# A change to a kernel

A Trainium2 kernel in Tile for eight cores. Each change is traced through the code before it is run; then its result is given, and at the end why.

## The inputs

From the reference program:

~~~python
kernel_name = 'mk_macaron_d1_jaxref_r8_fc11b5'
_drawn_inputs = setup_float32
def setup_float32(seed: int=0):
    np.random.seed(seed)
    _w = jnp.asarray
    def _L0_attn_setup():
        import math
        import jax, jax.numpy as jnp
        import numpy as np
        EMBED_DIM = 128
        NUM_HEADS = 16
        HEAD_DIM = EMBED_DIM // NUM_HEADS
        def _xavier(key, fan_in, fan_out):
            lim = math.sqrt(6.0 / (fan_in + fan_out))
            return jax.random.uniform(key, (fan_out, fan_in), jnp.float32, -lim, lim)
        key = jax.random.key(0)
        kx, kq, kk, kv, ko = jax.random.split(key, 5)
        B, L = (4, 256)
        x = jax.random.normal(kx, (B, L, EMBED_DIM), jnp.float32)
        return {'x': x, 'wq': _xavier(kq, EMBED_DIM, EMBED_DIM), 'bq': jnp.zeros((EMBED_DIM,), jnp.float32), 'wk': _xavier(kk, EMBED_DIM, EMBED_DIM), 'bk': jnp.zeros((EMBED_DIM,), jnp.float32), 'wv': _xavier(kv, EMBED_DIM, EMBED_DIM), 'bv': jnp.zeros((EMBED_DIM,), jnp.float32), 'wo': _xavier(ko, EMBED_DIM, EMBED_DIM), 'bo': jnp.zeros((EMBED_DIM,), jnp.float32)}
    _L0_attn_in = _L0_attn_setup()
    def _L0_ffn_setup():
        import jax, jax.numpy as jnp
        import numpy as np
        EMB = 128
        FF = 4 * EMB
        def _ternary(w):
            scale = jnp.maximum(jnp.mean(jnp.abs(w)), 1e-08)
            w_t = jnp.clip(jnp.round(w / scale), -1.0, 1.0)
            return w + jax.lax.stop_gradient(w_t - w)
        key = jax.random.key(0)
        kx, k1, k2, kb1, kb2 = jax.random.split(key, 5)
        x = jax.random.normal(kx, (4, 256, EMB), dtype=jnp.float32)
        lim1 = 1.0 / np.sqrt(EMB)
        lim2 = 1.0 / np.sqrt(FF)
        W1 = jax.random.uniform(k1, (FF, EMB), jnp.float32, -lim1, lim1)
        b1 = jax.random.uniform(kb1, (FF,), jnp.float32, -lim1, lim1)
        W2 = jax.random.uniform(k2, (EMB, FF), jnp.float32, -lim2, lim2)
        b2 = jax.random.uniform(kb2, (EMB,), jnp.float32, -lim2, lim2)
        return {'x': x, 'W1': W1, 'b1': b1, 'W2': W2, 'b2': b2}
    _L0_ffn_in = _L0_ffn_setup()
    _d = {'L0_attn_x': _L0_attn_in['x'], 'L0_attn_wq': _L0_attn_in['wq'], 'L0_attn_bq': _L0_attn_in['bq'], 'L0_attn_wk': _L0_attn_in['wk'], 'L0_attn_bk': _L0_attn_in['bk'], 'L0_attn_wv': _L0_attn_in['wv'], 'L0_attn_bv': _L0_attn_in['bv'], 'L0_attn_wo': _L0_attn_in['wo'], 'L0_attn_bo': _L0_attn_in['bo'], 'L0_ffn_W1': _L0_ffn_in['W1'], 'L0_ffn_b1': _L0_ffn_in['b1'], 'L0_ffn_W2': _L0_ffn_in['W2'], 'L0_ffn_b2': _L0_ffn_in['b2']}
    _x0 = _d['L0_attn_x']
    _d['L0_attn_x'] = jax.random.normal(jax.random.fold_in(jax.random.key(0), 1), (16, 512, 128), dtype=_x0.dtype)
    del _x0
    return _d
def setup_float32(seed=0):
    import zlib
    import numpy as np
    out = dict(_drawn_inputs(seed))
    spreads = {'L0_attn_bq': (0.0, 0.8),
     'L0_attn_bk': (0.0, 2.0),
     'L0_attn_bv': (0.0, 0.8),
     'L0_attn_bo': (0.0, 2.0)}
    factors = {'L0_attn_wq': 8.0,
     'L0_attn_wk': 8.0,
     'L0_attn_wv': 8.0,
     'L0_attn_wo': 8.0,
     'L0_ffn_b1': 8.0,
     'L0_ffn_b2': 64.0}
    for name, (base, spread) in spreads.items():
        noise = np.random.default_rng([zlib.crc32(name.encode()), seed]).standard_normal(out[name].shape)
        drawn = base * np.exp(spread * noise) if base else spread * noise
        out[name] = jnp.asarray(drawn.astype(out[name].dtype))
    for name, factor in factors.items():
        out[name] = (out[name] * factor).astype(out[name].dtype)
    return out
def setup_inputs():
    return {k: jnp.asarray(v).astype(jnp.bfloat16) for k, v in setup_float32(0).items()}
~~~

## The kernel

This version passes the check below. Parts that the changes do not touch are left out, as marked.

~~~python
import concourse.bass as bass
import concourse.tile as tile
from concourse import mybir
from concourse.masks import make_identity
F32 = mybir.dt.float32
F16 = mybir.dt.float16
U32 = mybir.dt.uint32
I32 = mybir.dt.int32
U16 = mybir.dt.uint16
BF16 = mybir.dt.bfloat16
ALU = mybir.AluOpType
ACT = mybir.ActivationFunctionType
AX = mybir.AxisListType
MS = 64.0
SHIFT = 70.0
ZMAX = 1e33
def input_shard_spec():
    return {"L0_attn_x": (("core_a", "core_b", "hbm"), None, None)}
def kernel(tc, ins, outs):
    nc = tc.nc
    x, out = ins["L0_attn_x"], outs[0]
    NB = x.shape[0]
    E = mybir.EngineType
    with (
        tc.tile_pool(name="const", bufs=1) as cp,
        tc.tile_pool(name="work", bufs=2) as wp,
        tc.tile_pool(name="pp", bufs=7) as pp,
        tc.tile_pool(name="psS", bufs=2, space=bass.MemoryType.PSUM) as psS,
        tc.tile_pool(name="psM", bufs=3, space=bass.MemoryType.PSUM) as psM,
        tc.manual_schedule(engines={E.PE, E.Activation, E.DVE, E.Pool}),
    ):
        xin = [cp.tile([128, 4, 128], BF16, name=f"xin{b}") for b in range(NB)]
        xv = [x[b].rearrange("(p c) d -> p c d", c=4) for b in range(NB)]
        w1 = cp.tile([128, 4, 128], BF16, name="w1")
        w2 = cp.tile([128, 512], BF16, name="w2")
        wl = {n: cp.tile([128, 128], BF16, name=n) for n in ("wq", "wk", "wv", "wo")}
        b1b = cp.tile([128, 4], BF16, name="b1b")
        b2b = cp.tile([128, 128], BF16, name="b2b")
        bob = cp.tile([128, 128], BF16, name="bob")
        brow = cp.tile([1, 1, 128], BF16, name="brow")
        bvc = cp.tile([128, 1], BF16, name="bvc")
# ... lines 42 to 53 left out
        wz = cp.tile([128, 512], BF16, name="wz")
        nc.vector.memset(wz[:].bitcast(U32), 0)
        def warm(n):
            pw = psM.tile([128, 512], F32, tag="A", name="pw")
            for _ in range(n):
                nc.tensor.matmul(out=pw[:], lhsT=wz[:, 0:128], rhs=wz[:], start=True, stop=True)
        idb = cp.tile([128, 128], BF16, name="idb")
        make_identity(nc, idb[:])
        nhalf = cp.tile([128, 4], F32, name="nhalf")
        nc.gpsimd.memset(nhalf[:], -0.5)
        wqk = cp.tile([128, 2, 2, 8, 16], BF16, name="wqk")
        nc.vector.memset(wqk[:].rearrange("p a g j i -> p (a g j i)").bitcast(U32), 0)
        nmax = []
        for i in range(2):
            t = cp.tile([128, 2, 16, 16], BF16, name=f"nmax{i}")
            nc.vector.memset(t[:].rearrange("p a h i -> p (a h i)").bitcast(U32), 0)
            nmax.append(t)
        onesf = cp.tile([128, 128], F32, name="onesf")
        nc.vector.memset(onesf[:], 1.0 / 65536.0)
        c256 = cp.tile([128, 128], BF16, name="c256")
        nc.vector.memset(c256[:], 1.0 / 256.0)
        c128 = cp.tile([128, 128], BF16, name="c128")
        nc.vector.memset(c128[:], 1.0 / 128.0)
        browp = cp.tile([1, 3, 16, 16], F16, name="browp")
        nc.vector.memset(browp[:].rearrange("p a h i -> p (a h i)").bitcast(U32), 0)
        idh = cp.tile([128, 128], F16, name="idh")
        nc.gpsimd.tensor_copy(out=idh[:], in_=idb[:])
        vx = cp.tile([128, NB * 16, 4, 9], F16, name="vx")
        nc.gpsimd.memset(vx[:, :, :, 8:9], 1.0)
        kt = []
        for b in range(NB):
            t = cp.tile([128, 4, 16, 16], F16, name=f"kt{b}")
            nc.gpsimd.memset(t[:].rearrange("p c h i -> p (c h i)").bitcast(U32), 0)
            kt.append(t)
        negm = cp.tile([128, 1], F16, name="negm")
        nc.gpsimd.memset(negm[:], -1.0 / 512.0)
        def stats(st, xs, c):
            nc.vector.bn_stats(out=st[:, c, :], in_=xs[:, c, :])
        def rstd(mv, st, rs, c0, n):
            for c in range(c0, c0 + n):
                nc.vector.bn_aggr(out=mv[:, c, :], in_=st[:, c, :])
            nc.gpsimd.tensor_scalar(out=rs[:, c0 : c0 + n], in0=mv[:, c0 : c0 + n, 1], scalar1=1.0, scalar2=1e-5, op0=ALU.mult, op1=ALU.add)
            nc.gpsimd.tensor_tensor(out=rs[:, c0 : c0 + n], in0=rs[:, c0 : c0 + n], in1=nhalf[:, :n], op=ALU.pow)
        def ln_tiles(n, tag):
            return [wp.tile([128, n, k] if k else [128, n], F32, tag=f"{tag}{nm}", name=nm) for nm, k in (("st", 6), ("mv", 2), ("rs", 0))]
        def ln_stats(xs, n, tag):
            st, mv, rs = ln_tiles(n, tag)
            for c0 in range(0, n, 2):
                stats(st, xs, c0)
                stats(st, xs, c0 + 1)
                rstd(mv, st, rs, c0, 2)
            return mv, rs
        def normalize(xs, n, tag, mv, rs, eng):
            xn = wp.tile([128, n, 128], F16, tag=tag + "xn", name="xn")
            for c in range(n):
                eng.tensor_scalar(out=xn[:, c, :], in0=xs[:, c, :], scalar1=mv[:, c, 0:1], scalar2=rs[:, c : c + 1],
                                  op0=ALU.subtract, op1=ALU.mult)
            return xn
        def turn(xn, n):
            ptt = psM.tile([128, n, 128], F16, tag="A", name="ptt")
            for c in range(n):
                nc.tensor.transpose(ptt[:, c, :], xn[:, c, :], idh[:])
            return ptt
        def ln_apply(xs, n, tag, mv, rs, xT=None):
            ptt = turn(normalize(xs, n, tag, mv, rs, nc.vector), n)
            if xT is None:
                xT = cp.tile([128, n, 128], F16, name=tag + "xT")
            nc.vector.tensor_copy(out=xT[:], in_=ptt[:])
            return xT
        def hidden(xT, n, tag):
            hs = wp.tile([128, 4, n, 128], F16, tag=tag + "h", name="hs")
            per = 1 if n == 4 else 2
            for c0 in range(0, 4, per):
                ph = psS.tile([128, per, n * 128], F32, tag="S", name="ph")
                for c in range(c0, c0 + per):
                    nc.tensor.matmul(out=ph[:, c - c0, :], lhsT=w1T[:, c, :], rhs=xT.rearrange("p n t -> p (n t)"), start=True, stop=True)
                for c in range(c0, c0 + per):
                    nc.scalar.activation(out=hs[:, c].rearrange("p n t -> p (n t)"), in_=ph[:, c - c0, :], func=ACT.Gelu, bias=b1f[:, c : c + 1])
                yield hs
        def all_of(gen):
            r = None
            for r in gen:
                pass
            return r
        def project_out(hs, n, py, resid):
            nc.tensor.matmul(out=py[:], lhsT=c256[:], rhs=b2b[:].unsqueeze(1).to_broadcast([128, n, 128]), start=True, stop=False)
            if resid is not None:
                nc.tensor.matmul(out=py[:], lhsT=idb[:], rhs=resid, start=False, stop=False)
            yield
            for c in range(4):
                for t in range(n):
                    nc.tensor.matmul(out=py[:, t, :], lhsT=hs[:, c, t, :], rhs=w2T[:, c, :], start=False, stop=(c == 3 and t == n - 1))
                yield
        wsum = cp.tile([128, 2], F32, name="wsum")
        thr = cp.tile([128, 2], F32, name="thr")
        nthr = cp.tile([128, 2], F32, name="nthr")
        def tern_sum(w, i, name):
            junk = cp.tile([128, 512], BF16, name=name + "j")
            nc.scalar.activation(out=junk[:], in_=w, func=ACT.Abs, accum_out=wsum[:, i : i + 1])
            pm = psM.tile([128, 512], F32, tag="A", name="pm")
            nc.tensor.matmul(out=pm[:, 0:1], lhsT=onesf[:], rhs=wsum[:, i : i + 1], start=True, stop=True)
            return pm
        def tern_cut(w, i, val, name, pm, between=None):
            nc.vector.tensor_scalar(out=thr[:, i : i + 1], in0=pm[:, 0:1], scalar1=1e-8, scalar2=0.5, op0=ALU.max, op1=ALU.mult)
            nc.vector.tensor_scalar(out=nthr[:, i : i + 1], in0=thr[:, i : i + 1], scalar1=-1.0, scalar2=None, op0=ALU.mult)
            pos = cp.tile([128, 512], BF16, name=name + "p")
            nc.vector.tensor_scalar(out=pos[:], in0=w, scalar1=thr[:, i : i + 1], scalar2=val, op0=ALU.is_gt, op1=ALU.mult)
            if between is not None:
                between()
            neg = cp.tile([128, 512], BF16, name=name + "n")
            nc.vector.tensor_scalar(out=neg[:], in0=w, scalar1=nthr[:, i : i + 1], scalar2=val, op0=ALU.is_lt, op1=ALU.mult)
            t = cp.tile([128, 512], BF16, name=name + "t")
            nc.vector.tensor_tensor(out=t[:], in0=pos[:], in1=neg[:], op=ALU.subtract)
            return t
# ... lines 168 to 174 left out
        b1f = cp.tile([128, 4], F32, name="b1f")
        nc.gpsimd.tensor_copy(out=b1f[:], in_=b1b[:])
        xn0 = wp.tile([128, 4, 128], F16, tag="l10xn", name="xn")
        nmr = cp.tile([128, 4], F32, name="nmr")
        def apply0(c0):
            nc.vector.scalar_tensor_tensor(out=nmr[:, c0 : c0 + 2], in0=mv0[:, c0 : c0 + 2, 0], scalar=-1.0, in1=rs0[:, c0 : c0 + 2], op0=ALU.mult, op1=ALU.mult)
            for c in range(c0, c0 + 2):
                nc.scalar.activation(out=xn0[:, c, :], in_=xin[0][:, c, :], func=ACT.Identity, scale=rs0[:, c : c + 1], bias=nmr[:, c : c + 1])
# ... lines 183 to 189 left out
        w1T = cp.tile([128, 4, 128], F16, name="w1T")
        pt = psM.tile([128, 4, 128], BF16, tag="A", name="pt1")
# ... lines 192 to 194 left out
        ptt = turn(xn0, 4)
        xT1 = [cp.tile([128, 4, 128], F16, name=f"l1{b}xT") for b in range(NB)]
# ... lines 197 to 200 left out
        py0 = psM.tile([128, 4, 128], F32, tag="po", bufs=1, name="py0")
# ... lines 202 to 205 left out
        w2T = cp.tile([128, 4, 128], F16, name="w2T")
        pt = psM.tile([128, 4, 128], BF16, tag="A", name="pt2")
# ... lines 208 to 211 left out
        ptt = turn(xn1, 4)
# ... lines 213 to 216 left out
        for _ in range(3):
# ... lines 218 to 221 left out
        pt = psM.tile([128, 4, 128], BF16, tag="A", name="pt3")
        for i, n in enumerate(("wq", "wk", "wv", "wo")):
            nc.tensor.transpose(pt[:, i, :], wl[n][:], idb[:])
        ids = cp.tile([128, 128], BF16, name="ids")
        nc.gpsimd.tensor_scalar(out=ids[:], in0=idb[:], scalar1=1.0 / MS, scalar2=0.0, op0=ALU.mult, op1=ALU.add)
        one1 = cp.tile([1, 1], F16, name="one1")
# ... lines 228 to 232 left out
        pb = psM.tile([128, 512], F32, tag="A", name="pb")
# ... lines 234 to 238 left out
        mv, rs = ln_stats(py0, 4, "l20")
# ... lines 240 to 245 left out
        wkvo = cp.tile([128, 3, 128], BF16, name="wkvo")
        nc.vector.tensor_copy(out=wkvo[:], in_=pt[:, 1:4, :])
        bqk = cp.tile([128, 6], F32, name="bqk")
        nc.vector.tensor_copy(out=bqk[:], in_=pb[:, 0:6])
        mask = cp.tile([128, 8], F32, name="mask")
        nc.vector.tensor_reduce(out=mask[:], in_=idb[:].rearrange("p (j i) -> p j i", j=8), axis=AX.X, op=ALU.add)
        bvb = cp.tile([128, 128], BF16, name="bvb")
        nc.gpsimd.tensor_copy(out=bvb[:], in_=bvc[:].to_broadcast([128, 128]))
        nc.scalar.preload_act_table_set("exp_and_others")
        py1 = psM.tile([128, 4, 128], F32, tag="A", name="py1")
        all_of(project_out(hs1, 4, py1, xin[1][:]))
        xn = normalize(py0, 4, "l20", mv, rs, nc.vector)
        x1 = [cp.tile([128, 4, 128], F32, name=f"x1_{b}") for b in range(NB)]
        nc.scalar.copy(out=x1[0][:], in_=py0[:])
        kT = [cp.tile([128, 2, 512], F16, name=f"k{b}") for b in range(NB)]
        kBD = cp.tile([128, NB * 16, 512], F16, name="kBD")
        kS = cp.tile([128, NB * 16, 128], F16, name="kS")
        qA = cp.tile([128, NB * 2, 512], F16, name="qA")
        xTs = [cp.tile([128, 4, 128], F16, name=f"xT2{b}") for b in range(NB)]
        xTc = [cp.tile([128, 4, 128], F16, name=f"xTc{b}") for b in range(NB)]
        def center(b, xn):
            pm = psM.tile([128, 512], F32, tag="A", name="pmean")
            for c in range(4):
                nc.tensor.matmul(out=pm[:, 0:1], lhsT=xn[:, c, :], rhs=negm[:], start=(c == 0), stop=(c == 3))
            nxb = wp.tile([128, 1], F32, tag="nxb", name="nxb")
            nc.vector.tensor_copy(out=nxb[:], in_=pm[:, 0:1])
            return nxb
        def project(b, i, g, on_act):
            dst = (qA[:, 2 * b + g, :], kT[b][:, g, :])[i]
            src = (xTs, xTc)[i][b]
            pq = psM.tile([128, 512], F32, tag="A", name="pq")
            nc.tensor.matmul(out=pq[:], lhsT=wqk[:, i, g].rearrange("p j i -> p (j i)"),
                             rhs=src[:].rearrange("p n t -> p (n t)"), start=True, stop=True)
            bias = bqk[:, i * 2 + g : i * 2 + g + 1]
            if on_act is None:
                nc.vector.tensor_scalar(out=dst[:, 0:256], in0=pq[:, 0:256], scalar1=bias, scalar2=None, op0=ALU.add)
                nc.scalar.activation(out=dst[:, 256:512], in_=pq[:, 256:512], func=ACT.Identity, bias=bias)
            elif on_act:
                nc.scalar.activation(out=dst, in_=pq[:], func=ACT.Identity, bias=bias)
            else:
                nc.vector.tensor_scalar(out=dst, in0=pq[:], scalar1=bias, scalar2=None, op0=ALU.add)
        def spread(b, h, eng):
            eng.tensor_scalar(out=kBD[:, 16 * b + h, :], in0=kT[b][:, h // 8, :], scalar1=mask[:, h % 8 : h % 8 + 1], scalar2=0.0, op0=ALU.mult, op1=ALU.add)
        def key_rows(b, on_act):
            pk = psM.tile([128, 4, 128], F32, tag="A", name="pk")
            for c in range(4):
                nc.tensor.matmul(out=pk[:, c, :], lhsT=xTc[b][:, c, :], rhs=wkvo[:, 0, :], start=True, stop=True)
            sq = wp.tile([128, 4, 16, 8], F32, tag="sq", name="sq")
            src = pk[:].rearrange("p c (h i) -> p c h i", h=16)
            if on_act:
                nc.scalar.activation(out=sq[:].rearrange("p c h i -> p c (h i)"), in_=pk[:], func=ACT.Square)
                nc.scalar.copy(out=kt[b][:].rearrange("p c h i -> p (c h) i")[:, :, 0:8], in_=pk[:].rearrange("p c (h i) -> p (c h) i", h=16))
            else:
                nc.vector.tensor_copy(out=kt[b][:, :, :, 0:8], in_=src)
                nc.gpsimd.tensor_tensor(out=sq[:], in0=kt[b][:, :, :, 0:8], in1=kt[b][:, :, :, 0:8], op=ALU.mult)
            return sq
        def select(b, sq):
            k = kt[b]
            n = wp.tile([128, 4, 16], F32, tag="n", name="n")
            nc.vector.tensor_reduce(out=n[:], in_=sq[:], axis=AX.X, op=ALU.add)
            yield
            m = wp.tile([128, 2, 16], U16, tag="m", name="m")
            nc.vector.tensor_tensor(out=m[:], in0=n[:, 2:4], in1=n[:, 0:2], op=ALU.is_gt)
            n2 = wp.tile([128, 2, 16], F32, tag="n2", name="n2")
            nc.vector.tensor_tensor(out=n2[:], in0=n[:, 2:4], in1=n[:, 0:2], op=ALU.max)
            nc.vector.copy_predicated(out=k[:, 0:2, :, 0:8], mask=m[:].unsqueeze(3).to_broadcast([128, 2, 16, 8]), data=k[:, 2:4, :, 0:8])
            yield
            m2 = wp.tile([128, 16], U16, tag="m2", name="m2")
            nc.vector.tensor_tensor(out=m2[:], in0=n2[:, 1], in1=n2[:, 0], op=ALU.is_gt)
            nc.vector.copy_predicated(out=k[:, 0, :, 0:8], mask=m2[:].unsqueeze(2).to_broadcast([128, 16, 8]), data=k[:, 1, :, 0:8])
            yield
            ptt = psM.tile([128, 2, 128], F16, tag="A", name="pks")
            for g in range(2):
                nc.tensor.transpose(ptt[:, g, :], k[:, 0, 8 * g : 8 * g + 8, :].rearrange("p j i -> p (j i)"), idh[:])
            ks = wp.tile([128, 2, 128], F16, tag="ks", name="ks")
            nc.vector.tensor_copy(out=ks[:], in_=ptt[:])
            return ks
        def spread_s(b, ks, h, eng):
            eng.tensor_scalar(out=kS[:, 16 * b + h, :], in0=ks[:, h // 8, :], scalar1=mask[:, h % 8 : h % 8 + 1], scalar2=0.0, op0=ALU.mult, op1=ALU.add)
        def values(b, on_act):
            pv = psM.tile([128, 4, 128], F32, tag="A", name="pv")
            for c in range(4):
                nc.tensor.matmul(out=pv[:, c, :], lhsT=xTs[b][:, c, :], rhs=wkvo[:, 1, :], start=True, stop=True)
            for c in range(4):
                src = pv[:, c].rearrange("p (h i) -> p h i", h=16)
                dst = vx[:, 16 * b : 16 * b + 16, c, 0:8]
                if on_act:
                    nc.scalar.copy(out=dst, in_=src)
                else:
                    nc.vector.tensor_copy(out=dst, in_=src)
        units = [(0, 0, 2), (0, 2, 2), (1, 0, 2), (1, 2, 1), (1, 3, 1)]
        LAST = units[-1]
        items = [(u, tuple(range(h, h + 2 // u[2]))) for u in units for h in range(0, 16, 2 // u[2])]
        qBt, pos_, Ps = {}, {}, {}
        x2 = {u: cp.tile([128, u[2], 128], F32, name=f"x2{i}") for i, u in enumerate(units)}
        xT3t = [cp.tile([128, 4, 128], F16, name=f"xT3{b}") for b in range(NB)]
        xT3 = {(b, c0, n): xT3t[b][:, c0 : c0 + n, :] for b, c0, n in units}
        zmax = cp.tile([128, len(units)], F32, name="zmax")
        def search(u, h, w):
            b, c0, n = u
            nm = nmax[units.index(u) % 2]
            for qc in range(n):
                c = c0 + qc
                pa = psM.tile([128, w, 128], F32, tag="A", name="pa")
                nc.tensor.matmul(out=pa[:], lhsT=qA[:, 2 * b + h // 8, c * 128 : c * 128 + 128], rhs=kS[:, 16 * b + h : 16 * b + h + w, :], start=True, stop=True)
                nc.vector.tensor_reduce(out=nm[:, qc, h : h + w, 8], in_=pa[:], axis=AX.X, op=ALU.max, negate=True)
        def shifted(u, g, heads):
            b, c0, n = u
            nm = nmax[units.index(u) % 2]
            pq = psM.tile([128, n * 128], F32, tag="A", name="pqB")
            for qc in range(n):
                nc.tensor.matmul(out=pq[:, qc * 128 : qc * 128 + 128], lhsT=nm[:, qc, 8 * g : 8 * g + 8, :].rearrange("p j i -> p (j i)"),
                                 rhs=ids[:], start=True, stop=True)
            t = wp.tile([128, n * 128], F16, tag="qB", bufs=4, name="qB")
            nc.vector.scalar_tensor_tensor(out=t[:], in0=pq[:], scalar=bqk[:, 4 + g : 5 + g], in1=qA[:, 2 * b + g, c0 * 128 : (c0 + n) * 128],
                                           op0=ALU.add, op1=ALU.add)
            for h in heads:
                qBt[u, h] = t
        def scores(u, hs_):
            b, c0, n = u
            s = psS.tile([128, len(hs_), 4, n * 128], F32, tag="S", name="s")
            for i, h in enumerate(hs_):
                for kc in range(4):
                    nc.tensor.matmul(out=s[:, i, kc, :], lhsT=kBD[:, 16 * b + h, kc * 128 : kc * 128 + 128], rhs=qBt[u, h][:], start=True, stop=True)
            P = pp.tile([128, len(hs_), 4, n * 128], BF16, tag="P", name="P")
            nc.scalar.activation(out=P[:], in_=s[:], func=ACT.Exp)
            for i, h in enumerate(hs_):
                Ps[u, h] = P[:, i]
        def weigh(u, hs_):
            b, c0, n = u
            if hs_[0] == 0:
                pos_[u] = psM.tile([128, n, 16, 9], F32, tag="po", bufs=1, name="po")
            for h in hs_:
                for qc in range(n):
                    for kc in range(4):
                        nc.tensor.matmul(out=pos_[u][:, qc, h, :], lhsT=Ps[u, h][:, kc, qc * 128 : qc * 128 + 128],
                                         rhs=vx[:, 16 * b + h, kc, :], start=(kc == 0), stop=(kc == 3))
        def finish(u, po, check, eng):
            b, c0, n = u
            i = units.index(u)
            rz = wp.tile([128, n, 16], F32, tag="rz", name="rz")
            nc.vector.reciprocal(out=rz[:], in_=po[:, :, :, 8])
            on = wp.tile([128, n, 16, 8], F16, tag="on", name="on")
            nc.vector.tensor_tensor(out=on[:], in0=po[:, :, :, 0:8], in1=rz[:].unsqueeze(3).to_broadcast([128, n, 16, 8]), op=ALU.mult)
            if check:
                nc.vector.tensor_reduce(out=zmax[:, i : i + 1], in_=po[:, :, :, 8], axis=AX.XY, op=ALU.max)
            yield
            pz = psM.tile([128, n, 128], F32, tag="A", name="pz")
            nc.tensor.matmul(out=pz[:], lhsT=c128[:], rhs=bob[:].unsqueeze(1).to_broadcast([128, n, 128]), start=True, stop=False)
            nc.tensor.matmul(out=pz[:], lhsT=bvb[:], rhs=wkvo[:, 2, :].unsqueeze(1).to_broadcast([128, n, 128]), start=False, stop=False)
            ptt = psM.tile([128, n, 128], F16, tag="A", name="pot")
            for qc in range(n):
                nc.tensor.transpose(ptt[:, qc, :], on[:, qc].rearrange("p h i -> p (h i)"), idh[:])
            oT = wp.tile([128, n, 128], F16, tag="oT", name="oT")
            nc.vector.tensor_copy(out=oT[:], in_=ptt[:])
            yield
            for qc in range(n):
                nc.tensor.matmul(out=pz[:, qc, :], lhsT=oT[:, qc, :], rhs=wkvo[:, 2, :], start=False, stop=(qc == n - 1))
            nc.vector.tensor_tensor(out=x2[u][:], in0=pz[:], in1=x1[b][:, c0 : c0 + n, :], op=ALU.add)
            yield
            st, mv, rs = ln_tiles(n, "l3")
            for c in range(n):
                stats(st, x2[u], c)
            rstd(mv, st, rs, 0, n)
            yield
            xn = normalize(x2[u], n, "l3", mv, rs, eng)
            if eng is nc.gpsimd:
                yield
                yield
            yield
            ptt = turn(xn, n)
            nc.vector.tensor_copy(out=xT3[u], in_=ptt[:])
        def prepare(b):
            st, mv, rs = ln_tiles(4, f"l2{b}")
            for c in range(4):
                stats(st, x1[b], c)
                if c % 2:
                    yield
            rstd(mv, st, rs, 0, 4)
            yield
            yield
            xn = normalize(x1[b], 4, f"l2{b}", mv, rs, nc.gpsimd)
            for _ in range(5):
                yield
            ptt = turn(xn, 4)
            yield
            nxb = center(b, xn)
            nc.vector.tensor_copy(out=xTs[b][:], in_=ptt[:])
            yield
            nc.vector.tensor_scalar(out=xTc[b][:], in0=xTs[b][:], scalar1=nxb[:, 0:1], scalar2=None, op0=ALU.add)
            yield
            sq = key_rows(b, False)
            yield
            project(b, 1, 0, True)
            yield
            yield
            t = select(b, sq)
            for _ in range(3):
                next(t)
                yield
            try:
                next(t)
            except StopIteration as e:
                ks = e.value
            project(b, 0, 0, True)
            for h in range(8):
                spread_s(b, ks, h, nc.gpsimd)
            yield
            project(b, 1, 1, True)
            for h in range(8, 16):
                spread_s(b, ks, h, nc.gpsimd)
            yield
            project(b, 0, 1, True)
            yield
            for h in range(16):
                spread(b, h, nc.gpsimd)
            values(b, False)
        nm2 = cp.tile([128, 4, 8, 16], BF16, name="nm2")
        nc.gpsimd.memset(nm2[:].rearrange("p c h i -> p (c h i)").bitcast(U32), 0)
        def redo(us):
            pall = cp.tile([128, NB * 16, 4, 9], F32, name="pall")
            qs = cp.tile([128, 512], F16, name="qs")
            qc_ = cp.tile([128, 512], F16, name="qc_")
            kc_ = cp.tile([128, 512], F16, name="kc_")
            vc = cp.tile([128, 4, 9], F16, name="vc")
            mx = cp.tile([128, 4], BF16, name="mx")
            Pr = cp.tile([128, 4, 512], BF16, name="Pr")
            bs = sorted({u[0] for u in us})
            with tc.For_i(2 * bs[0], 2 * bs[-1] + 2, 1) as bg:
                nc.vector.tensor_copy(out=qc_[:], in_=qA[:, bass.ds(bg, 1), :].rearrange("p o k -> p (o k)"))
                with tc.For_i(0, 8, 1) as j:
                    nc.vector.tensor_copy(out=kc_[:], in_=kBD[:, bass.ds(bg * 8 + j, 1), :].rearrange("p o k -> p (o k)"))
                    for qc in range(4):
                        pa = psM.tile([128, 512], F32, tag="A", name="ra")
                        nc.tensor.matmul(out=pa[:], lhsT=qc_[:, qc * 128 : qc * 128 + 128], rhs=kc_[:], start=True, stop=True)
                        nc.vector.tensor_reduce(out=mx[:, qc : qc + 1], in_=pa[:], axis=AX.X, op=ALU.max, negate=True)
                    nc.vector.tensor_copy(out=nm2[:, :, bass.ds(j, 1), 8], in_=mx[:].unsqueeze(2))
                pq = psM.tile([128, 512], F32, tag="A", name="rqB")
                for qc in range(4):
                    nc.tensor.matmul(out=pq[:, qc * 128 : qc * 128 + 128], lhsT=nm2[:, qc].rearrange("p j i -> p (j i)"),
                                     rhs=ids[:], start=True, stop=True)
                nc.vector.tensor_tensor(out=qs[:], in0=pq[:], in1=qc_[:], op=ALU.add)
                with tc.For_i(0, 8, 1) as j:
                    nc.vector.tensor_copy(out=kc_[:], in_=kBD[:, bass.ds(bg * 8 + j, 1), :].rearrange("p o k -> p (o k)"))
                    nc.vector.tensor_copy(out=vc[:], in_=vx[:, bass.ds(bg * 8 + j, 1), :, :].rearrange("p o c i -> p (o c) i"))
                    for half in range(2):
                        s = psS.tile([128, 2, 512], F32, tag="S", name="rs")
                        for i in range(2):
                            kc = half * 2 + i
                            nc.tensor.matmul(out=s[:, i, :], lhsT=kc_[:, kc * 128 : kc * 128 + 128], rhs=qs[:], start=True, stop=True)
                        nc.scalar.activation(out=Pr[:, half * 2 : half * 2 + 2, :], in_=s[:], func=ACT.Exp)
                    po = psM.tile([128, 4, 9], F32, tag="A", name="rpo")
                    for qc in range(4):
                        for kc in range(4):
                            nc.tensor.matmul(out=po[:, qc, :], lhsT=Pr[:, kc, qc * 128 : qc * 128 + 128], rhs=vc[:, kc, :],
                                             start=(kc == 0), stop=(kc == 3))
                    nc.vector.tensor_copy(out=pall[:, bass.ds(bg * 8 + j, 1), :, :].rearrange("p o c i -> p (o c) i"), in_=po[:])
            for b, c0, n in us:
                all_of(finish((b, c0, n), pall[:, 16 * b : 16 * b + 16, c0 : c0 + n, :].rearrange("p h c i -> p c h i"), False, nc.vector))
        def flagged(i, n):
            big = wp.tile([128, n], F32, tag=f"big{i}", name="big")
            nc.vector.tensor_scalar(out=big[:], in0=zmax[:, i : i + n], scalar1=ZMAX, scalar2=None, op0=ALU.is_gt)
            pf = psM.tile([128, 512], F32, tag="A", name="pf")
            nc.tensor.matmul(out=pf[0:1, 0:n], lhsT=one_col[:], rhs=big[:], start=True, stop=True)
            flag = wp.tile([1, 1], I32, tag=f"flag{i}", name="flag")
            nc.vector.tensor_reduce(out=flag[:], in_=pf[0:1, 0:n], axis=AX.X, op=ALU.max)
            return flag
        def guard(flag, us):
            v = nc.values_load(flag[0:1, 0:1], skip_runtime_bounds_check_because="only compared with zero")
            with tc.If(v > 0, preferred_fallthrough_block=False):
                redo(us)
        one_col = cp.tile([128, 1], F32, name="one_col")
        nc.gpsimd.memset(one_col[:], 1.0)
        ptt = turn(xn, 4)
        nxb = center(0, xn)
        warm(2)
        nc.vector.tensor_copy(out=xTs[0][:], in_=ptt[:])
        nc.vector.tensor_scalar(out=xTc[0][:], in0=xTs[0][:], scalar1=nxb[:, 0:1], scalar2=None, op0=ALU.add)
        project(0, 0, 0, None)
        sq = key_rows(0, True)
        project(0, 1, 0, True)
        warm(4)
        sel = select(0, sq)
        next(sel)
        next(sel)
        next(sel)
        try:
            next(sel)
        except StopIteration as e:
            ks = e.value
        for h in range(2):
            spread_s(0, ks, h, nc.vector)
        plan = []
        blocks = [(units[0], range(8, 16))]
        blocks += [(u, range(g * 8, g * 8 + 8)) for u in units[1:] for g in range(2)]
        due = None
        for u, hs_ in blocks:
            if u == units[2] and due is not None:
                plan.append(due)
                due = None
            for h in hs_[::4]:
                plan.append((search, (u, h, 4), 2 * u[2]))
                if due is not None:
                    plan.append(due)
                    due = None
            due = (shifted, (u, hs_[0] // 8, hs_), 0)
        plan.append(due)
        nxt = 8
        def ahead():
            nonlocal nxt
            fn, args, n = plan.pop(0)
            fn(*args)
            nxt += n
        def target(k):
            return min(64 if k > 24 else 32, k + 14) if k > 5 else 8 + 2 * k
        search(units[0], 0, 2)
        spread(0, 0, nc.vector)
        spread(0, 1, nc.vector)
        shifted(units[0], 0, (0, 1))
        for h in range(2, 8):
            spread_s(0, ks, h, nc.vector)
        spread(0, 2, nc.vector)
        spread(0, 3, nc.vector)
        for h in range(4, 8):
            spread(0, h, nc.gpsimd)
        nc.scalar.copy(out=x1[1][:], in_=py1[:])
        start = {
            0: [lambda: search(units[0], 2, 2), lambda: shifted(units[0], 0, (2, 3)), lambda: project(0, 1, 1, True)],
            1: [lambda: search(units[0], 4, 4), lambda: project(0, 0, 1, False), lambda: values(0, True)],
            2: [lambda: shifted(units[0], 0, range(4, 8))],
        }
        background = [prepare(1)]
        last_bg = None
        ov = out.rearrange("(r b) (p c) d -> b p r c d", b=NB, c=4)
        def send(b, c0, n, py, us):
            m = cp.tile([128, n, 128], BF16, name=f"mine{b}{c0}")
            for u in us:
                part = slice(u[1] - c0, u[1] - c0 + u[2])
                nc.vector.tensor_tensor(out=m[:, part, :], in0=py[:, part, :], in1=x2[u][:], op=ALU.add)
            every = cp.tile([128, 8, n * 128], BF16, name=f"every{b}{c0}")
            with tc.collective(replica_groups=[list(range(8))], shared_outs=[every[:]], sems=1) as cc:
                (recv,) = cc.sems
                cc.remote_dma_broadcast_einops(every[:], m[:].rearrange("p n d -> p (n d)"), remote_sem=recv, repeat="R p f -> S p R f")
                cc.wait_inc(recv, 16, acquire=[every[:]])
            nc.sync.dma_start(out=ov[b][:, :, c0 : c0 + n, :], in_=every[:].rearrange("p r (c d) -> p r c d", c=n))
        def second():
            flag = flagged(0, 3)
            yield
            yield
            guard(flag, units[:3])
            yield
            nc.scalar.preload_act_table_set("gelu_and_others")
            hs = all_of(hidden(xT3t[0][:], 4, "f"))
            hs2 = all_of(hidden(xT3[units[2]], 2, "f2"))
            nc.scalar.preload_act_table_set("exp_and_others")
            yield
            py = psM.tile([128, 4, 128], F32, tag="A", name="py")
            all_of(project_out(hs, 4, py, None))
            send(0, 0, 4, py, units[:2])
            yield
            py = psM.tile([128, 2, 128], F32, tag="A", name="py")
            all_of(project_out(hs2, 2, py, None))
            send(1, 0, 2, py, units[2:3])
        waiting = []
        hold = 0
        for k, (u, h) in enumerate(items):
            scores(u, h)
            waiting.append((u, h))
            for f in start.get(k, ()):
                f()
            if k == 0:
                for h in range(8, 16):
                    spread_s(0, ks, h, nc.gpsimd)
                for h in range(8, 16):
                    spread(0, h, nc.gpsimd)
            while k > 1 and plan and (nxt < target(k) or (plan[0][2] == 0 and nxt <= target(k))):
                ahead()
            for i, t in enumerate(background[:2]):
                if i and t is last_bg:
                    break
                try:
                    next(t)
                except StopIteration:
                    background.remove(t)
            if hold:
                hold -= 1
                continue
            for _ in range(2):
                if len(waiting) > 2:
                    pu, ph = waiting.pop(0)
                    weigh(pu, ph)
                    if ph[-1] == 15:
                        t = finish(pu, pos_[pu], True, nc.vector if pu == units[3] else nc.gpsimd)
                        next(t)
                        background.insert(0, t)
                        if pu == units[2]:
                            last_bg = second()
                            background.append(last_bg)
                        hold = 2
                        break
        for t in background:
            all_of(t)
        guard(flagged(3, 1), units[3:4])
        for pu, ph in waiting:
            weigh(pu, ph)
        nc.scalar.preload_act_table_set("gelu_and_others")
        t = finish(LAST, pos_[LAST], True, nc.vector)
        next(t)
        next(t)
        flag = flagged(4, 1)
        next(t)
        hs = all_of(hidden(xT3[units[3]], 1, "f3"))
        all_of(t)
        py = psM.tile([128, 1, 128], F32, tag="A", name="py")
        all_of(project_out(hs, 1, py, None))
        send(1, 2, 1, py, units[3:4])
        guard(flag, [LAST])
        hs = all_of(hidden(xT3[LAST], 1, "f3"))
        py = psM.tile([128, 1, 128], F32, tag="A", name="py")
        all_of(project_out(hs, 1, py, None))
        send(1, 3, 1, py, [LAST])
~~~

## The check

Each version is built for the chip and then run in the instruction-level simulator with its race detector on. The run must end, and the outputs must be finite and agree with the reference within bounds. A version can fail by a data race, a semaphore race, a deadlock, NaN or inf, wrong values, a read of memory that it has not written, or a refusal by the build. The simulator fills memory that was never written with NaN and refuses most reads of bytes that still belong to an earlier tile. Tile gives a tile its slot at its first write; tiles of one tag take their slots in the order in which the code first writes them, while other ready work may be reordered; a deadlock over slots is found when the kernel is built. The race detector takes semaphore waits and drains, with what follows from them, as order. Queue order serves between TensorE's matmuls and transposes, except in the row-tile case below; on another engine it does not order a compute instruction's write after an earlier compute instruction's read, whatever the distance. It also counts as data races, when nothing orders them, two engines on one PSUM bank and 32-partition quadrant, reads included; two matmuls from different row tiles of one tiling mode into one bank and quadrant; and two Pool instructions in which different Q7 cores both read or both write the same 16 partitions, the cores being counted from each operand's start partition. A wait on an engine's compute instruction covers its earlier compute instructions. Most reads of SBUF or PSUM bytes last written under another tensor's name are refused, padding included.

## Change 1, to the kernel above

~~~diff
--- before.py
+++ after.py
@@ -92,7 +92,7 @@
         def rstd(mv, st, rs, c0, n):
             for c in range(c0, c0 + n):
                 nc.vector.bn_aggr(out=mv[:, c, :], in_=st[:, c, :])
-            nc.gpsimd.tensor_scalar(out=rs[:, c0 : c0 + n], in0=mv[:, c0 : c0 + n, 1], scalar1=1.0, scalar2=1e-5, op0=ALU.mult, op1=ALU.add)
+            nc.vector.tensor_scalar(out=rs[:, c0 : c0 + n], in0=mv[:, c0 : c0 + n, 1], scalar1=1e-5, scalar2=None, op0=ALU.add)
             nc.gpsimd.tensor_tensor(out=rs[:, c0 : c0 + n], in0=rs[:, c0 : c0 + n], in1=nhalf[:, :n], op=ALU.pow)
         def ln_tiles(n, tag):
             return [wp.tile([128, n, k] if k else [128, n], F32, tag=f"{tag}{nm}", name=nm) for nm, k in (("st", 6), ("mv", 2), ("rs", 0))]
@@ -297,7 +297,7 @@
                 nc.scalar.copy(out=kt[b][:].rearrange("p c h i -> p (c h) i")[:, :, 0:8], in_=pk[:].rearrange("p c (h i) -> p (c h) i", h=16))
             else:
                 nc.vector.tensor_copy(out=kt[b][:, :, :, 0:8], in_=src)
-                nc.gpsimd.tensor_tensor(out=sq[:], in0=kt[b][:, :, :, 0:8], in1=kt[b][:, :, :, 0:8], op=ALU.mult)
+                nc.vector.tensor_tensor(out=sq[:], in0=kt[b][:, :, :, 0:8], in1=kt[b][:, :, :, 0:8], op=ALU.mult)
             return sq
         def select(b, sq):
             k = kt[b]
@@ -380,7 +380,7 @@
                     for kc in range(4):
                         nc.tensor.matmul(out=pos_[u][:, qc, h, :], lhsT=Ps[u, h][:, kc, qc * 128 : qc * 128 + 128],
                                          rhs=vx[:, 16 * b + h, kc, :], start=(kc == 0), stop=(kc == 3))
-        def finish(u, po, check, eng):
+        def finish(u, po, check, lnt=None):
             b, c0, n = u
             i = units.index(u)
             rz = wp.tile([128, n, 16], F32, tag="rz", name="rz")
@@ -402,18 +402,17 @@
             for qc in range(n):
                 nc.tensor.matmul(out=pz[:, qc, :], lhsT=oT[:, qc, :], rhs=wkvo[:, 2, :], start=False, stop=(qc == n - 1))
             nc.vector.tensor_tensor(out=x2[u][:], in0=pz[:], in1=x1[b][:, c0 : c0 + n, :], op=ALU.add)
-            yield
-            st, mv, rs = ln_tiles(n, "l3")
+            st, mv, rs = lnt or ln_tiles(n, "l3")
             for c in range(n):
                 stats(st, x2[u], c)
             rstd(mv, st, rs, 0, n)
             yield
-            xn = normalize(x2[u], n, "l3", mv, rs, eng)
-            if eng is nc.gpsimd:
+            if lnt is None:
                 yield
-                yield
-            yield
-            ptt = turn(xn, n)
+                apply3(u, mv, rs)
+        def apply3(u, mv, rs):
+            n = u[2]
+            ptt = turn(normalize(x2[u], n, "l3", mv, rs, nc.vector), n)
             nc.vector.tensor_copy(out=xT3[u], in_=ptt[:])
         def prepare(b):
             st, mv, rs = ln_tiles(4, f"l2{b}")
@@ -428,41 +427,58 @@
             for _ in range(5):
                 yield
             ptt = turn(xn, 4)
-            yield
             nxb = center(b, xn)
             nc.vector.tensor_copy(out=xTs[b][:], in_=ptt[:])
-            yield
             nc.vector.tensor_scalar(out=xTc[b][:], in0=xTs[b][:], scalar1=nxb[:, 0:1], scalar2=None, op0=ALU.add)
             yield
             sq = key_rows(b, False)
             yield
-            project(b, 1, 0, True)
-            yield
-            yield
+            project(b, 1, 0, False)
+            later = list(range(16))
+            def key():
+                if later:
+                    spread(b, later.pop(0), nc.gpsimd)
             t = select(b, sq)
             for _ in range(3):
                 next(t)
+                key()
                 yield
+            project(b, 1, 1, False)
+            key()
+            yield
             try:
                 next(t)
             except StopIteration as e:
                 ks = e.value
-            project(b, 0, 0, True)
-            for h in range(8):
-                spread_s(b, ks, h, nc.gpsimd)
-            yield
-            project(b, 1, 1, True)
-            for h in range(8, 16):
-                spread_s(b, ks, h, nc.gpsimd)
-            yield
-            project(b, 0, 1, True)
-            yield
-            for h in range(16):
-                spread(b, h, nc.gpsimd)
+            key()
+            yield
+            project(b, 0, 0, False)
+            for h in range(4):
+                spread_s(b, ks, h, nc.vector)
+            key()
+            yield
+            for h in range(4, 8):
+                spread_s(b, ks, h, nc.vector)
+            key()
+            yield
+            project(b, 0, 1, False)
+            key()
+            yield
+            for h in range(8, 12):
+                spread_s(b, ks, h, nc.vector)
+            key()
+            yield
+            for h in range(12, 16):
+                spread_s(b, ks, h, nc.vector)
+            key()
+            yield
             values(b, False)
+            while later:
+                key()
+                yield
         nm2 = cp.tile([128, 4, 8, 16], BF16, name="nm2")
         nc.gpsimd.memset(nm2[:].rearrange("p c h i -> p (c h i)").bitcast(U32), 0)
-        def redo(us):
+        def redo(us, lnt):
             pall = cp.tile([128, NB * 16, 4, 9], F32, name="pall")
             qs = cp.tile([128, 512], F16, name="qs")
             qc_ = cp.tile([128, 512], F16, name="qc_")
@@ -501,7 +517,7 @@
                                              start=(kc == 0), stop=(kc == 3))
                     nc.vector.tensor_copy(out=pall[:, bass.ds(bg * 8 + j, 1), :, :].rearrange("p o c i -> p (o c) i"), in_=po[:])
             for b, c0, n in us:
-                all_of(finish((b, c0, n), pall[:, 16 * b : 16 * b + 16, c0 : c0 + n, :].rearrange("p h c i -> p c h i"), False, nc.vector))
+                all_of(finish((b, c0, n), pall[:, 16 * b : 16 * b + 16, c0 : c0 + n, :].rearrange("p h c i -> p c h i"), False, lnt))
         def flagged(i, n):
             big = wp.tile([128, n], F32, tag=f"big{i}", name="big")
             nc.vector.tensor_scalar(out=big[:], in0=zmax[:, i : i + n], scalar1=ZMAX, scalar2=None, op0=ALU.is_gt)
@@ -510,10 +526,11 @@
             flag = wp.tile([1, 1], I32, tag=f"flag{i}", name="flag")
             nc.vector.tensor_reduce(out=flag[:], in_=pf[0:1, 0:n], axis=AX.X, op=ALU.max)
             return flag
-        def guard(flag, us):
+        def guard(flag, us, table, lnt=None):
             v = nc.values_load(flag[0:1, 0:1], skip_runtime_bounds_check_because="only compared with zero")
             with tc.If(v > 0, preferred_fallthrough_block=False):
-                redo(us)
+                redo(us, lnt)
+                nc.scalar.preload_act_table_set(table)
         one_col = cp.tile([128, 1], F32, name="one_col")
         nc.gpsimd.memset(one_col[:], 1.0)
         ptt = turn(xn, 4)
@@ -521,19 +538,22 @@
         warm(2)
         nc.vector.tensor_copy(out=xTs[0][:], in_=ptt[:])
         nc.vector.tensor_scalar(out=xTc[0][:], in0=xTs[0][:], scalar1=nxb[:, 0:1], scalar2=None, op0=ALU.add)
+        sq = key_rows(0, True)
         project(0, 0, 0, None)
-        sq = key_rows(0, True)
         project(0, 1, 0, True)
         warm(4)
         sel = select(0, sq)
         next(sel)
         next(sel)
         next(sel)
+        spread(0, 0, nc.vector)
+        spread(0, 1, nc.vector)
         try:
             next(sel)
         except StopIteration as e:
             ks = e.value
-        for h in range(2):
+        warm(2)
+        for h in range(4):
             spread_s(0, ks, h, nc.vector)
         plan = []
         blocks = [(units[0], range(8, 16))]
@@ -557,25 +577,21 @@
             fn(*args)
             nxt += n
         def target(k):
-            return min(64 if k > 24 else 32, k + 14) if k > 5 else 8 + 2 * k
+            return min(64 if k > 25 else 32, k + 14) if k > 5 else 8 + 2 * k
         search(units[0], 0, 2)
-        spread(0, 0, nc.vector)
-        spread(0, 1, nc.vector)
         shifted(units[0], 0, (0, 1))
+        search(units[0], 2, 2)
+        for h in range(4, 8):
+            spread_s(0, ks, h, nc.vector)
         for h in range(2, 8):
-            spread_s(0, ks, h, nc.vector)
-        spread(0, 2, nc.vector)
-        spread(0, 3, nc.vector)
-        for h in range(4, 8):
             spread(0, h, nc.gpsimd)
         nc.scalar.copy(out=x1[1][:], in_=py1[:])
         start = {
-            0: [lambda: search(units[0], 2, 2), lambda: shifted(units[0], 0, (2, 3)), lambda: project(0, 1, 1, True)],
+            0: [lambda: shifted(units[0], 0, (2, 3)), lambda: project(0, 1, 1, True)],
             1: [lambda: search(units[0], 4, 4), lambda: project(0, 0, 1, False), lambda: values(0, True)],
             2: [lambda: shifted(units[0], 0, range(4, 8))],
         }
         background = [prepare(1)]
-        last_bg = None
         ov = out.rearrange("(r b) (p c) d -> b p r c d", b=NB, c=4)
         def send(b, c0, n, py, us):
             m = cp.tile([128, n, 128], BF16, name=f"mine{b}{c0}")
@@ -588,12 +604,12 @@
                 cc.remote_dma_broadcast_einops(every[:], m[:].rearrange("p n d -> p (n d)"), remote_sem=recv, repeat="R p f -> S p R f")
                 cc.wait_inc(recv, 16, acquire=[every[:]])
             nc.sync.dma_start(out=ov[b][:, :, c0 : c0 + n, :], in_=every[:].rearrange("p r (c d) -> p r c d", c=n))
-        def second():
+        def second(t):
             flag = flagged(0, 3)
             yield
-            yield
-            guard(flag, units[:3])
-            yield
+            for _ in t:
+                yield
+            guard(flag, units[:3], "exp_and_others")
             nc.scalar.preload_act_table_set("gelu_and_others")
             hs = all_of(hidden(xT3t[0][:], 4, "f"))
             hs2 = all_of(hidden(xT3[units[2]], 2, "f2"))
@@ -620,9 +636,7 @@
                     spread(0, h, nc.gpsimd)
             while k > 1 and plan and (nxt < target(k) or (plan[0][2] == 0 and nxt <= target(k))):
                 ahead()
-            for i, t in enumerate(background[:2]):
-                if i and t is last_bg:
-                    break
+            for t in background[:2]:
                 try:
                     next(t)
                 except StopIteration:
@@ -635,31 +649,31 @@
                     pu, ph = waiting.pop(0)
                     weigh(pu, ph)
                     if ph[-1] == 15:
-                        t = finish(pu, pos_[pu], True, nc.vector if pu == units[3] else nc.gpsimd)
+                        t = finish(pu, pos_[pu], True)
                         next(t)
-                        background.insert(0, t)
-                        if pu == units[2]:
-                            last_bg = second()
-                            background.append(last_bg)
+                        background.insert(0, second(t) if pu == units[2] else t)
+                        if pu == units[3]:
+                            flag3 = flagged(3, 1)
                         hold = 2
                         break
         for t in background:
             all_of(t)
-        guard(flagged(3, 1), units[3:4])
+        nc.scalar.preload_act_table_set("gelu_and_others")
+        guard(flag3, units[3:4], "gelu_and_others")
         for pu, ph in waiting:
             weigh(pu, ph)
-        nc.scalar.preload_act_table_set("gelu_and_others")
-        t = finish(LAST, pos_[LAST], True, nc.vector)
+        hs = all_of(hidden(xT3[units[3]], 1, "f3"))
+        lnt = ln_tiles(1, "l4")
+        t = finish(LAST, pos_[LAST], True, lnt)
         next(t)
         next(t)
         flag = flagged(4, 1)
         next(t)
-        hs = all_of(hidden(xT3[units[3]], 1, "f3"))
-        all_of(t)
         py = psM.tile([128, 1, 128], F32, tag="A", name="py")
         all_of(project_out(hs, 1, py, None))
+        guard(flag, [LAST], "gelu_and_others", lnt)
+        apply3(LAST, *lnt[1:])
         send(1, 2, 1, py, units[3:4])
-        guard(flag, [LAST])
         hs = all_of(hidden(xT3[LAST], 1, "f3"))
         py = psM.tile([128, 1, 128], F32, tag="A", name="py")
         all_of(project_out(hs, 1, py, None))
~~~

### Trace

1. Hunks in order.
- `rstd`: the epsilon add moves from Pool to `nc.vector.tensor_scalar` with one scalar; it touches `mv`, `rs`.
- `key_rows`: the square of `kt` moves from Pool to VectorE; it touches `sq`.
- `finish`: `eng` becomes `lnt`, one yield goes, and normalize, turn and copy move into `apply3`.
- `prepare(1)`: yields change, projections move to VectorE, `spread_s` goes to VectorE in fours, and `key()` issues one `spread` per step on Pool.
- `redo`, `guard`: `lnt` is passed, and a table preload is added inside the If.
- Prologue: `key_rows` before `project(0, 0, 0)`; spreads 0 and 1 and `search(units[0], 2, 2)` earlier; `warm(2)` added.
- `target`: 24 becomes 25. `start[0]` loses a search.
- `second(t)` drives the finish generator itself; `last_bg` goes.
- Tail: `flag3` made in the loop, `lnt` with tag prefix `l4`, a deferred `apply3`, `send(1, 2, ...)` after the last guard.

2. `rstd`: `in0=mv[:, c0 : c0 + n, 1], scalar1=1e-5, scalar2=None, op0=ALU.add` is (var + 1e-5), the same value as times 1.0 plus 1e-5. Operands are F32 in SBUF, and the one-scalar form is used already for `nthr`. `bn_aggr` then `tensor_scalar` is a VectorE read after write; the Trainium skill's VectorE page warns that the pipeline drain does not make this safe, but Tile tracks both accesses and emits the wait. The Pool pow then reads `rs`, another tracked edge.

3. `key_rows`: VectorE reads `kt[b][:, :, :, 0:8]` twice, F16, both at partition 0, so no quadrant mismatch, and writes F32 `sq`. `kt` is written on the line before. This closes.

4. Prologue, who writes before each read. `key_rows(0, True)` needs `xTc[0]` and `wkvo`: both precede it. `spread(0, 0, nc.vector)` reads `kT[0][:, 0]` and `mask`; `project(0, 1, 0, True)` wrote the former, and the `mask` reduce is earlier. `spread_s` for h 0..3 precedes both searches: `search(units[0], 0, 2)` reads `kS` 0,1 and `search(units[0], 2, 2)` reads 2,3. The start[1] search reads `kS` 4..7, issued before the loop. `shifted(units[0], 0, (0, 1))` reads all eight heads of `nm`; `nmax` was zeroed, and other heads are masked by `kBD`. Scores k=2 takes `qBt[u, 2]` from start[0] and `kBD` 2 from Pool, both issued earlier.

5. Can tag "A" (three slots) run out in the prologue? `py1` stays live to `nc.scalar.copy(out=x1[1][:], in_=py1[:])`. With it: `ptt` and `pmean` make three; `pmean` is read before `warm(2)` takes a slot. Then `pk` and `pq` make three, and the next `pq` waits for `pk`, whose ScalarE reads precede the next projections in program order. `pw` is never read and frees after its matmuls. The long-lived `py1` across many "A" tiles also shows that slots come from a free pool, not a fixed rotation. No cycle.

6. `prepare(1)` trips, one step per k. k=0 and 1: stats; k=2: rstd; k=3: yield; k=4: normalize; k=5..8: yields; k=9: turn, center, `xTs`, `xTc`; k=10: key_rows; k=11: `project(1, 1, 0)`, select part 1, `key()` h=0; k=12, 13: h=1, 2; k=14: `project(1, 1, 1)`, h=3; k=15: `ks`, h=4; k=16: `qA[2]`, `spread_s` 0..3, h=5; k=17: 4..7, h=6; k=18: `qA[3]`, h=7; k=19: `spread_s` 8..11, h=8; k=20: 12..15, h=9; k=21: values, h=10; k=22..26: h=11..15; it stops at k=27.
Does `spread` read an unwritten `kT[1]` half? h 0..7 follow k=11, and h=8 at k=19 follows k=14. Select is advanced three times and then ended, matching its three yields.

7. Are unit 2's searches and scores late enough? `nxt` reaches 32 with units 0 and 1; a search of unit 2 needs target above 32, first at k=26 (min(64, 40) = 40). `qA[2]`, `qA[3]` and `kS` 16..31 are complete by k=20. Are they early enough? k=26 runs two searches, `nxt` 40; k=27 (41) gives 44; k=30 (44) allows `shifted` for group 0 since 44 <= 44. Scores of unit 2 begin at k=32. Group 1: k=31 gives 48, k=35 gives 50, k=36 shifts; head 8 is at k=40. `kBD` 16..31 was done at k=26. Closed.

8. Weigh schedule: sixteen items are weighed by k=17, 32 by k=33, 48 by k=49, 56 by k=57, 62 by k=63; two LAST items remain. So `flag3` is bound at k=57, after `finish` wrote `zmax` column 3 in its first step. `flagged(0, 3)` runs at k=50, after column 2 was written at k=49.
`second`: k=50 flag, k=51 `pz`, k=52 `x2` and rstd, k=53 yield, k=54 `apply3`, the guard and both hiddens, k=55 and k=56 sends. Unit 3's finish starts at k=57, runs k=58..61, and does not overlap. `xT3[units[3]]` is written at k=61, before the tail's `hidden`.

9. "A" tiles held across yields: only `pz`, over one yield. For unit 0 that is k=18 to 19, beside `pot` and a single `pq` tile. `prepare` no longer holds `ptt` over a yield. At most three are live anywhere.

10. Tail. `lnt = ln_tiles(1, "l4")`, a non-empty list, so `lnt or ...` takes it. Its three yields match `next(t)` three times: after the third, `x2[LAST]`, `mv` and `rs` are written. `apply3(LAST, *lnt[1:])` gets `mv`, `rs`. Inside the If, `redo` rewrites the same `x2` and `lnt` tiles with `check` False, so either path leaves written values. Unit 3's redo takes None, uses "l3" tiles and calls `apply3` itself, before `hidden(xT3[units[3]], ...)`.

11. `py` is now live across the last If. Does redo deadlock on two remaining slots? `ra`, `rqB`, `rpo` are used one at a time; `finish` needs `pz` and `pot` together, which with `py` makes three; with `lnt` given there is no `turn` inside. It fits exactly. `pz` of LAST and `pf` were read earlier. "po" is not used inside the If.

12. Tables: `preload_act_table_set(table)` in the If restores the set active before it; redo's Exp is met with gelu active for `flag3`, and the ScalarE page says the compiler places a load before every activation needing one. After the If, both paths have gelu, or exp for `second`.

13. Sends: moving `send(1, 2, ...)` puts two sends without an If between them, the arrangement already at k=55 and 56. Each has its own `mine`, `every` and collective semaphore block, and every core runs the same four in the same order. `x2[units[3]]` is not touched by LAST's redo.

14. Space: `l4` adds three tiny tags of two buffers; growth is small. The left-out lines define `hs1`, `mv0`, `rs0` and early transposes; the changed signatures (`finish`, `guard`, `redo`, `second`) have all callers printed.

15. Weighing: no fault was met. The riskiest new access is `py` read in `send` after the If; `finish` skipping `apply3` when `lnt` is given keeps it at three slots. What remains uncertain is only the builder's handling of a preload and live PSUM tile around the If. The forecast is that it passes.

Verdict before the run: it passes the check (chance of passing: 86 in 100).

### Result

The version deadlocked.

~~~text
concourse.bass_interp.DeadlockException: Deadlock detected!
Tile ra_2437 (needed by I-2403, BassTileConditionalBlock from kernel.py::531) is waiting for a slot of tag 'A' of pool 'psM' (bufs=3); only 1 of that tag's slots is held (by py_2390), but this control-flow block can't start until as many are free as its body uses.
If the tiles on a line above must be live at the same time, raise bufs= for their tag or give some of them another tag.
Core 0, ins I-2515, InstTensorScalarPtr from kernel.py::109 deadlocked waiting for instruction I-2508, InstTensorTensor from kernel.py::404 to complete in instruction I-2515
Core 0, ins I-2515, InstTensorScalarPtr from kernel.py::109 deadlocked waiting for instruction I-2512, InstTensorTensor from kernel.py::96 to complete in instruction I-2515
Core 0, ins I-2515, InstTensorScalarPtr from kernel.py::109 deadlocked waiting for instruction I-2510, InstBNStatsAggregate from kernel.py::94 to complete in instruction I-2515
Core 0, ins I-2515, InstTensorScalarPtr from kernel.py::109 deadlocked waiting for instruction I-2403, BassTileConditionalBlock from kernel.py::531 to start in instruction I-2515
Core 0, ins I-2517, InstMatmult from kernel.py::115 deadlocked waiting for instruction I-2515, InstTensorScalarPtr from kernel.py::109 to complete in instruction I-2517
Core 0, ins I-2517, InstMatmult from kernel.py::115 deadlocked waiting for instruction I-2504, InstMatmult from kernel.py::398 to start in instruction I-2517
Core 0, ins I-2517, InstMatmult from kernel.py::115 deadlocked waiting for instruction I-2403, BassTileConditionalBlock from kernel.py::531 to start in instruction I-2517
Core 0, ins I-2518, InstTensorCopy from kernel.py::416 deadlocked waiting for instruction I-2517, InstMatmult from kernel.py::115 to complete in instruction I-2518
Core 0, ins I-2518, InstTensorCopy from kernel.py::416 deadlocked waiting for instruction I-2515, InstTensorScalarPtr from kernel.py::109 to start in instruction I-2518
[cut]
~~~

## Trying a fix

The message says that `ra_2437` needs a slot of tag 'A', and that block I-2403 cannot start until as many slots are free as its body uses; `py_2390` holds one of three. The body reuses tag "A" for `ra`, `rqB`, `rpo`, `pz` and `pot`, and `pz` and `pot` are live together. It asks for more than the two slots left, so the count in step 11, which adds the held `py` to the peak of two, is not the block's rule. The change set this off by moving `send(1, 2, 1, py, units[3:4])`, the only reader of `py`, below `guard(flag, [LAST], ...)`. `apply3` (lines 109, 115, 416) only waits behind the block. While `py` stays in tag "A" and is written before the guard, the read must precede the guard too, so here the send moves back; a fourth slot would need PSUM. The other two guards have no pending tag "A" reader.

~~~diff
--- before.py
+++ after.py
@@ -672,7 +672,7 @@
         py = psM.tile([128, 1, 128], F32, tag="A", name="py")
         all_of(project_out(hs, 1, py, None))
+        send(1, 2, 1, py, units[3:4])
         guard(flag, [LAST], "gelu_and_others", lnt)
         apply3(LAST, *lnt[1:])
-        send(1, 2, 1, py, units[3:4])
         hs = all_of(hidden(xT3[LAST], 1, "f3"))
         py = psM.tile([128, 1, 128], F32, tag="A", name="py")
~~~

The add in `send` now reads `py` before the If, so all three slots can be free when the block starts. The send before the last guard is the order of the passing kernel, and `x2[units[3]]` is not rewritten by the redo of LAST. The `lnt` tiles stay live over the If, but under tags `l4` that its body never allocates. A race or wrong value hidden by the failed build remains possible, though none is visible; passing is likely. Chance of passing: 87 in 100.

The patched version passed the check.

The run confirms that with the add of `send` ahead of the last guard the block can start, and that no second fault appears; the patched version was not run on a chip. The patch cures the fault. It gives up one placement of the change, `send` after `apply3`, so the collective is now issued before the If. The rest of the change stays, and no other printed place needs mending.

## Why change 1 failed

The rule that decides the case is in the message: this control-flow block can't start until as many slots of tag 'A' are free as its body uses, whatever the body's peak of live tiles. In the kernel before the change the last read of `py` stood in `send`, ahead of `guard(flag, [LAST])`, so no "A" tile had to live across the If.

On a chip. The build stops while the instructions are being ordered, so no program exists and nothing reaches a chip.

The trace in hindsight. Step 11 went wrong. It saw that `py` is live across the last If, then closed with "It fits exactly." That counted tiles live at one moment inside the body, as for straight-line code, and assumed without checking that the block may start with two free slots and reuse them inside.

The printed code gave the warning: `guard(flag, [LAST], "gelu_and_others", lnt)` stands between the write of `py` and its only reader in `send`, and the diff shows the old order, with `send` first.

Step 9's "At most three are live anywhere" is no proof for a block's entry. Step 13 considered the moved `send` for its collective, its buffers and `x2[units[3]]`, but not for how long it held `py`. Step 15 named the right access and repeated the wrong closing line.

Two smaller slips did not bear on the verdict. Step 7 puts the `shifted` of unit 2's group 0 at k=30, but `if u == units[2] and due is not None` also holds for unit 2's second block, so that entry stands before the search of head 8 and runs at k=26, where 40 <= 40. Step 1 says that one yield leaves `finish`; the diff takes out three: the one before `ln_tiles`, one of the two in the `nc.gpsimd` branch, and the one before `turn`.

To carry over. When a change moves the last read of a pooled tile past a `tc.If`, count the slots of its tag that are free at the block's start against what the whole body uses, not against the body's peak of live tiles.
